# Sharing the per-tile edge counting between the Vector and Scalar engines, and moving the FFN feature extraction earlier in the quarter loop

A Trainium2 kernel in raw Bass, reviewed for correctness before it was run.

## The reference

~~~python
import numpy as np
import jax
import jax.numpy as jnp
def _softmax(x, axis=-1):
    return jax.nn.softmax(x, axis=axis)
def _gelu(x):
    return jax.nn.gelu(x, approximate=True)
def _silu(x):
    return jax.nn.silu(x)
def _sigmoid(x):
    return jax.nn.sigmoid(x)
def _layernorm(x, axis=-1, eps=1e-05):
    m = jnp.mean(x, axis=axis, keepdims=True)
    v = jnp.var(x, axis=axis, keepdims=True)
    return (x - m) / jnp.sqrt(v + eps)
def _scatter_add(tgt, idx, src, axis=0):
    return tgt.at[idx].add(src)
def _segment_sum(src, seg, n):
    return jax.ops.segment_sum(src, seg, n)
kernel_name = 'mk_gnn_ffn_d1_gnn_r8_0d09bc'
def setup_inputs(seed: int=0):
    np.random.seed(seed)
    _w = jnp.asarray
    def _rec_inputs():
        import jax
        import jax.numpy as jnp
        _gk = jax.random.key(seed)
        x = -0.000125 + 0.9999 * jax.random.normal(jax.random.fold_in(_gk, 1), (8192, 512), jnp.float32)
        src = jax.random.randint(jax.random.fold_in(_gk, 2), (131072,), 0, 8192, jnp.int32)
        dst = jax.random.randint(jax.random.fold_in(_gk, 3), (131072,), 0, 8192, jnp.int32)
        _o = jnp.argsort(dst, stable=True)
        src = src[_o]
        dst = dst[_o]
        edge_weight = jax.random.uniform(jax.random.fold_in(_gk, 12), (131072,), jnp.float32, 0.0, 0.999998)
        return (x, src, dst, edge_weight)
    x, src, dst, edge_weight = _rec_inputs()
    def _L0_gnn_setup():
        import jax, jax.numpy as jnp
        import numpy as np
        N_NODES = 8192
        N_EDGES = 65536
        FEAT_DIM = 512
        EMBED_DIM = 512
        key = jax.random.key(seed)
        k1, k2, k3, k4, k5 = jax.random.split(key, 5)
        x = jax.random.normal(k1, (N_NODES, FEAT_DIM), dtype=jnp.float32)
        limit = float(np.sqrt(6.0 / (EMBED_DIM + FEAT_DIM)))
        weight = jax.random.uniform(k2, (EMBED_DIM, FEAT_DIM), dtype=jnp.float32, minval=-limit, maxval=limit)
        row = jax.random.randint(k3, (N_EDGES,), 0, N_NODES, dtype=jnp.int64)
        col = jax.random.randint(k4, (N_EDGES,), 0, N_NODES, dtype=jnp.int64)
        vals = jax.random.uniform(k5, (N_EDGES,), dtype=jnp.float32)
        return {'x': x, 'weight': weight, 'row': row, 'col': col, 'vals': vals}
    _L0_gnn_all = _L0_gnn_setup()
    _L0_gnn_in = {k: v for k, v in _L0_gnn_all.items() if k in ('weight',)}
    del _L0_gnn_all
    def _L0_ffn_setup():
        import jax, jax.numpy as jnp
        import numpy as np
        MARK_AX = 0
        OP_MUL = 1
        OPCODE_BASE = 2
        ALU_LO, ALU_HI = (64, 80)
        AX_CARRY_LO, AX_CARRY_HI = (96, 112)
        OUTPUT_LO, OUTPUT_HI = (128, 144)
        NIB_A, NIB_B, RESULT, OP_START = (0, 1, 2, 3)
        GE_DIM = 160
        N_POS = 8
        N_LAYERS = 7
        OPCODE = 27
        def _decode_nibble(x16):
            return jnp.argmax(x16 > 0.5, axis=-1).astype(x16.dtype)
        key = jax.random.key(seed)
        k1, k2, k3 = jax.random.split(key, 3)
        x_bd = jax.random.uniform(k1, (4, 1024, 512), dtype=jnp.float32)
        W = jax.random.normal(k2, (N_LAYERS, GE_DIM, GE_DIM), dtype=jnp.float32) * 0.05
        b = jax.random.normal(k3, (N_LAYERS, GE_DIM), dtype=jnp.float32) * 0.01
        return {'x_bd': x_bd, 'W': W, 'b': b}
    _L0_ffn_all = _L0_ffn_setup()
    _L0_ffn_in = {k: v for k, v in _L0_ffn_all.items() if k in ('W', 'b')}
    del _L0_ffn_all
    return {'x': x, 'src': src, 'dst': dst, 'edge_weight': edge_weight, 'L0_gnn_weight': _L0_gnn_in['weight'], 'L0_ffn_W': _L0_ffn_in['W'], 'L0_ffn_b': _L0_ffn_in['b']}
def reference(x, src, dst, edge_weight, L0_gnn_weight, L0_ffn_W, L0_ffn_b):
    import jax
    import jax.numpy as jnp
    def _L0_gnn_ref(x, weight, row, col, vals):
        import jax, jax.numpy as jnp
        import numpy as np
        N_NODES = 8192
        N_EDGES = 65536
        FEAT_DIM = 512
        EMBED_DIM = 512
        h = jnp.einsum('nf,ef->ne', x, weight)
        msgs = vals[:, None] * h[col]
        out = jax.ops.segment_sum(msgs, row, num_segments=N_NODES)
        return out
    def _L0_ffn_ref(x_bd, W, b):
        import jax, jax.numpy as jnp
        import numpy as np
        MARK_AX = 0
        OP_MUL = 1
        OPCODE_BASE = 2
        ALU_LO, ALU_HI = (64, 80)
        AX_CARRY_LO, AX_CARRY_HI = (96, 112)
        OUTPUT_LO, OUTPUT_HI = (128, 144)
        NIB_A, NIB_B, RESULT, OP_START = (0, 1, 2, 3)
        GE_DIM = 160
        N_POS = 8
        N_LAYERS = 7
        OPCODE = 27
        def _decode_nibble(x16):
            return jnp.argmax(x16 > 0.5, axis=-1).astype(x16.dtype)
        B, S, D = x_bd.shape
        mask = (x_bd[..., MARK_AX] >= 0.5) & (x_bd[..., OP_MUL] >= 0.5)
        a_lo = _decode_nibble(x_bd[..., ALU_LO:ALU_LO + 16])
        a_hi = _decode_nibble(x_bd[..., ALU_HI:ALU_HI + 16])
        b_lo = _decode_nibble(x_bd[..., AX_CARRY_LO:AX_CARRY_LO + 16])
        b_hi = _decode_nibble(x_bd[..., AX_CARRY_HI:AX_CARRY_HI + 16])
        op_val = x_bd[..., OPCODE_BASE + OPCODE]
        x_ge = jnp.zeros((B, S, N_POS, GE_DIM), dtype=x_bd.dtype)
        x_ge = x_ge.at[..., 0, NIB_A].set(a_lo)
        x_ge = x_ge.at[..., 1, NIB_A].set(a_hi)
        x_ge = x_ge.at[..., 0, NIB_B].set(b_lo)
        x_ge = x_ge.at[..., 1, NIB_B].set(b_hi)
        x_ge = x_ge.at[..., :, OP_START + OPCODE].set(op_val[..., None])
        h = x_ge
        for i in range(N_LAYERS):
            h = jnp.einsum('bspd,ed->bspe', h, W[i]) + b[i]
            if i < N_LAYERS - 1:
                h = jax.nn.relu(h)
        res_lo = jnp.clip(jnp.round(h[..., 0, RESULT]), 0, 15).astype(jnp.int32)
        res_hi = jnp.clip(jnp.round(h[..., 1, RESULT]), 0, 15).astype(jnp.int32)
        m = mask[..., None].astype(x_bd.dtype)
        add_lo = 2.0 * jax.nn.one_hot(res_lo, 16, dtype=x_bd.dtype) * m
        add_hi = 2.0 * jax.nn.one_hot(res_hi, 16, dtype=x_bd.dtype) * m
        out = x_bd.at[..., OUTPUT_LO:OUTPUT_LO + 16].add(add_lo)
        out = out.at[..., OUTPUT_HI:OUTPUT_HI + 16].add(add_hi)
        return out
    x = x + _L0_gnn_ref(_layernorm(x, axis=-1), L0_gnn_weight, src, dst, edge_weight)
    x = x + _L0_ffn_ref(_layernorm(x, axis=-1)[None], L0_ffn_W, L0_ffn_b)[0]
    return x
_drawn_inputs = setup_inputs
def setup_inputs(seed=0):
    import zlib
    import numpy as np
    out = dict(_drawn_inputs(seed))
    spreads = {}
    factors = {}
    for name, (base, spread) in spreads.items():
        noise = np.random.default_rng([zlib.crc32(name.encode()), seed]).standard_normal(out[name].shape)
        drawn = base * np.exp(spread * noise) if base else spread * noise
        out[name] = jnp.asarray(drawn.astype(out[name].dtype))
    for name, factor in factors.items():
        out[name] = (out[name] * factor).astype(out[name].dtype)
    return out
~~~

## The kernel before

This version passed the check below.

Parts that the change does not touch are left out, as marked.

~~~python
from contextlib import ExitStack
import concourse.bass as bass
from concourse import mybir
F32 = mybir.dt.float32
F32R = mybir.dt.float32r
I32 = mybir.dt.int32
BF16 = mybir.dt.bfloat16
ALU = mybir.AluOpType
ACT = mybir.ActivationFunctionType
AX_X = mybir.AxisListType.X
def gnn_ffn(nc, x, src, dst, edge_weight, gnn_w, ffn_w, ffn_b, out):
    P = 128
    N, D = x.shape
    E = src.shape[0]
    T = N // P
    COLS = E // P
    CHUNKS = COLS + T
    BLK = 16
    ROWS = CHUNKS * P
    KD = D // P
    REC = 3
    Q = 8
    S_ITERS = COLS // (4 * Q)
    RING = 8
    PART = 4
    LAG = PART - 1
    AGG = 4
    LOADS = 8
    L, G = ffn_w.shape[0], ffn_w.shape[1]
    GH = G // 2
    GP = 96
    LH = L - 2
    NT = 4
    QUARTERS = 4
    QT = T // QUARTERS
    SLOTS = QT * P
    GROUPS = QT // NT
    FIRST_PACK = 2
    GS = 256
    PASSES = SLOTS // GS
    MARK_AX, OP_MUL, OPVAL = 0, 1, 2 + 27
    IN_A, IN_B, IN_OP, RESULT = 0, 1, 3 + 27, 2
    NIB0, OUT0 = 64, 128
    EPS = 1e-5
    MAGIC = float(3 << 22)
    ZW = 272
    assert CHUNKS % (2 * BLK) == 0 and S_ITERS * 2 == T
    ctx = ExitStack()
    with ctx:
        def sb(name, shape, dt=F32):
            return ctx.enter_context(nc.sbuf_tensor(name, shape, dt))
        def sem(name):
            return ctx.enter_context(nc.semaphore(name))
        h_dram = nc.dram_tensor("h_rows", [N, D], F32, kind="Internal").ap()
        rec_dram = nc.dram_tensor("edge_records", [ROWS, REC], F32, kind="Internal").ap()
        x1 = sb("x1", [P, T, D])
        REGION = 12352
        region = sb("region", [P, REGION])
        at = [0]
        def carve(n, dt=F32):
            at[0] += n
            assert at[0] <= REGION, at[0]
            v = region[:, at[0] - n:at[0]]
            return v if dt == F32 else v.bitcast(dt)
        src_i = carve(COLS, I32)
        dst_i = carve(COLS, I32)
        weight = carve(COLS)
        tile_f = carve(COLS)
        local_i = carve(COLS, I32)
        w_load = carve(KD * D).rearrange("p (k f) -> p k f", k=KD)
        wT = carve(KD * D).rearrange("p (k f) -> p k f", k=KD)
        tail = carve(4 * D)
        xn = tail[:, 0:D]
        xnT = tail[:, D:2 * D].rearrange("p (k n) -> p k n", k=KD)
        h_out = tail[:, 2 * D:4 * D].rearrange("p (s f) -> p s f", s=2)
        junk = tail[:, 0:COLS].bitcast(BF16).rearrange("p (s t) -> p s t", s=2)
        is_first = tail[0:T, 0:CHUNKS]
        iota_c = carve(CHUNKS)[0:T, :]
        src_f = h_out.rearrange("p s f -> p (s f)")
        tile_i = w_load.rearrange("p k f -> p (k f)")[:, 0:COLS].bitcast(I32)
        gathered = region[:, 0:RING * D].rearrange("p (s f) -> p s f", s=RING)
        hi = sb("hi", [P, PART, D], F32R)
        lo = sb("lo", [P, PART, D], F32R)
        onehot = sb("onehot", [P, PART, P], F32R)
        at[0] = 0
        slot_hot = carve(QT * P).rearrange("p (t n) -> p t n", t=QT)
        nib = carve(QT * 64).rearrange("p (t j) -> p t j", t=QT)
        hot = carve(NT * 2 * 16).rearrange("p (t s j) -> p t s j", t=NT, s=2)
        picks = carve(3 * QT).rearrange("p (t c) -> p t c", t=QT)
        mark_axis = carve(QT).rearrange("p (t c) -> p t c", t=QT)
        f_top = carve(QT * 4).rearrange("p (t g) -> p t g", t=QT)
        f_val = carve(QT * 4).rearrange("p (t g) -> p t g", t=QT)
        marked = carve(T)
        place = carve(T)
        all_sd = carve(T)
        all_rstd = carve(T)
        all_mean = carve(T)
        gain = carve(T)
        shift = carve(T)
        f_in = carve(T * 5).rearrange("p (t c) -> p t c", t=T)
        assert at[0] >= RING * D
        both = carve(SLOTS + P)
        packed = both[0:GP, :]
        f_res = both[GP:GP + 1, 0:4 * GS].rearrange("p (s n) -> p s n", s=2)
        answer = carve((SLOTS + P) // 2)[0:1, :].bitcast(BF16)
        all_fwT = carve(2 * LH * 2 * GP)[0:GP, :]
        fwT = all_fwT.rearrange("p (h l e) -> p h l e", h=2, l=LH)
        all_fw_in = carve(4 * GP)[0:GP, :]
        fw_in = all_fw_in.rearrange("p (s e) -> p s e", s=2)
        act_f = carve(4 * 2 * GS)[0:GP, :].rearrange("p (b h n) -> p b h n", b=2, h=2)
        fw_load = act_f.rearrange("p b h n -> p (b h n)")[0:GH, 0:2 * LH * G].rearrange("p (h l d) -> p h l d", h=2, l=LH)
        junk_b = carve(D // 2).bitcast(BF16)
        iota_t = sb("iota_t", [P, T])
        iota_p = sb("iota_p", [P, P])
        ident = sb("ident", [P, P])
        before = sb("before", [P, P])
        ones = sb("ones", [P, P])
        zeros = sb("zeros", [P, ZW])
        below = sb("below", [P, T + 1])
        count = sb("count", [P, T])
        counter = sb("counter", [P, 2, T])
        hit = sb("hit", [P, 2, T])
        tot_i = sb("tot_i", [T, 2], I32)
        n_chunks = sb("n_chunks", [T, 2])
        first = sb("first", [T, 1])
        first_diag = sb("first_diag", [T, T])
        flags = sb("flags", [1, CHUNKS + 8], I32)
        rank_f = sb("rank_f", [P, 4 * Q])
        rank_i = sb("rank_i", [P, 4 * Q], I32)
        row_a = sb("row_a", [P, 4 * Q], I32)
        row_b = sb("row_b", [P, 4 * Q], I32)
        row_c = sb("row_c", [P, 4 * Q], I32)
        row = sb("row", [P, 4 * Q], I32)
        rec = sb("rec", [P, 4 * Q, REC])
        stats = sb("stats", [P, 6])
        mv = sb("mv", [P, 2])
        sd = sb("sd", [P, 1])
        rstd = sb("rstd", [P, 1])
        eps = sb("eps", [P, 1])
        meta = sb("meta", [P, 2, BLK, REC])
        all_sum = sb("all_sum", [P, T])
        all_sq = sb("all_sq", [P, T])
        neg_mean = sb("neg_mean", [P, 1])
        f_twice = sb("f_twice", [P, NT])
        upto = sb("upto", [1, QT + 1])
        rev = sb("rev", [P, 64])
        starts = sb("starts", [1, QUARTERS, QT + 4], I32)
        filled = sb("filled", [1, 1])
        active = sb("active", [1, QUARTERS, PASSES], I32)
        zero_row = sb("zero_row", [1, QT])
        f_both = sb("f_both", [P, NT])
        f_both_i = sb("f_both_i", [P, 3, NT], I32)
        f_pair = sb("f_pair", [P, NT, 2])
        ones_b = sb("ones_b", [1, P], BF16)
        bias = sb("bias", [GP, 2, L - 1])
        fw_out = sb("fw_out", [GP, 2])
        b_out = sb("b_out", [1, 1])
        psum = ctx.enter_context(nc.psum_tensor("psum", [P, 8 * D], F32))
        def bank(i, n=1):
            return psum[:, i * D:(i + n) * D]
        s_src, s_dst, s_wt, s_w = sem("src_loaded"), sem("dst_loaded"), sem("weight_loaded"), sem("w_loaded")
        s_x = [sem(f"x_loaded{i}") for i in range(LOADS)]
        s_fill = sem("records_cleared")
        s_const = sem("constants")
        s_v = sem("vector_steps")
        s_cnt = sem("counted")
        s_tot = sem("totals")
        s_nch = sem("chunks_per_tile")
        s_first = sem("first_chunks")
        s_diag = sem("first_diag_ready")
        s_base = sem("group_bases")
        s_isf = sem("is_first_ready")
        s_flagm = sem("flags_summed")
        s_flags = sem("flags_ready")
        s_wtr, s_wev = sem("w_transposed"), sem("w_evacuated")
        s_split = sem("edges_split")
        s_rank = sem("rank_steps")
        s_row = sem("rows_ready")
        s_rec = sem("records_ready")
        s_scat = [sem(f"scattered{q}") for q in range(4)]
        s_var, s_sd, s_xn = sem("variance"), sem("deviation"), sem("normalised")
        s_tr, s_tev, s_mm, s_hev = sem("transposed"), sem("xnT_ready"), sem("multiplied"), sem("h_evacuated")
        s_hst = [sem(f"h_stored{u}") for u in range(2)]
        s_meta = [sem(f"meta_loaded{u}") for u in range(2)]
        s_gat = [sem(f"rows_gathered{k}") for k in range(RING)]
        s_hi = sem("hi_ready")
        s_op = sem("operands_ready")
        s_done = sem("chunks_summed")
        s_aggfree = sem("agg_banks_free")
        s_x1 = sem("x1_ready")
        s_st = sem("ln_steps")
        s_conv = sem("row_steps")
        s_fw, s_fin, s_fb = sem("ffn_w_loaded"), sem("ffn_in_loaded"), sem("ffn_b_loaded")
        s_fz = sem("ffn_in_cleared")
        s_fwt, s_fwe = sem("ffn_w_transposed"), sem("ffn_w_evacuated")
        s_ev = sem("tile_steps")
        s_norm = sem("normalise_steps")
        s_gain = sem("gain_and_shift_ready")
        s_alldev = sem("all_deviations")
        s_seq = sem("place_steps")
        s_y = sem("outputs_but_one_hots")
        s_ln = sem("feature_steps")
        s_mark = sem("marks_ready")
        s_rank2 = sem("quarter_ranked")
        s_place = sem("quarter_placed")
        s_hotf = sem("slot_hots_ready")
# ... lines 207 to 218 left out
        def wait_apart(eng, *waits):
            for _, register, step_by in waits:
                eng.reg_add(register, register, step_by)
            eng.wait_ge(s_const, 8)
            for semaphore, register, _ in waits:
                eng.wait_ge(semaphore, register)
# ... lines 225 to 232 left out
        def normalise(eng, h):
# ... lines 234 to 240 left out
            eng.wait_ge(s_norm, 2 * h + 1)
            eng.tensor_tensor(picks, picks, wide(all_rstd, 3), ALU.mult)
            eng.tensor_tensor(nib, nib, wide(all_rstd, 64), ALU.mult).then_inc(s_norm, 1)
        @block.sync
        def _(sp):
# ... lines 246 to 248 left out
            for i in range(LOADS):
                n = T // LOADS
                sp.dma_start(x1[:, i * n:(i + 1) * n, :],
                             x[i * n * P:(i + 1) * n * P, :].rearrange("(t p) f -> p t f", p=P)).then_inc(s_x[i], 16)
            sp.wait_ge(s_const, 8)
            for i in range(ROWS * REC // P // ZW):
                sp.dma_start(rec_dram.rearrange("(p r) c -> p (r c)", p=P)[:, i * ZW:(i + 1) * ZW],
                             zeros[:, :]).then_inc(s_fill, 16)
            sp.wait_ge(s_split, 4)
            sp.dma_start(w_load, gnn_w.rearrange("(k p) f -> p k f", p=P)).then_inc(s_w, 16)
            with sp.Fori(0, S_ITERS) as it:
# ... lines 260 to 271 left out
            with nc.allow_non_contiguous_dma(reason="columns of the first layer, and the biases: a few hundred words"):
# ... lines 273 to 276 left out
                for h in range(2):
                    e = slice(h * GH, (h + 1) * GH)
                    sp.dma_start(bias[0:GH, h, :], ffn_b[0:L - 1, e].rearrange("l e -> e l")).then_inc(s_fb, 16)
                    sp.dma_start(fw_out[0:GH, h:h + 1], ffn_w[L - 1, RESULT:RESULT + 1, e].rearrange("a e -> e a")
                                 ).then_inc(s_fb, 16)
# ... lines 282 to 293 left out
        def _(pool):
            pool.memset(zeros[:, :], 0.0).then_inc(s_const, 1)
            pool.iota(iota_t[:, :], [[1, T]], base=0, channel_multiplier=0,
                      allow_small_or_imprecise_dtypes=True).then_inc(s_const, 1)
            pool.iota(iota_p[:, :], [[1, P]], base=0, channel_multiplier=0,
                      allow_small_or_imprecise_dtypes=True).then_inc(s_const, 1)
            pool.iota(iota_c, [[1, CHUNKS]], base=0, channel_multiplier=0,
                      allow_small_or_imprecise_dtypes=True).then_inc(s_const, 1)
            pool.iota(rev[:, :], [[0, 4], [-1, 16]], base=16, channel_multiplier=0,
                      allow_small_or_imprecise_dtypes=True).then_inc(s_const, 1)
            pool.memset(ones[:, :], 1.0).then_inc(s_const, 1)
            pool.wait_ge(s_const, 6)
            pool.affine_select(out=before[:, :], in_=ones[:, :], compare_op=ALU.is_gt, fill=0.0, base=0,
                               pattern=[[1, P]], channel_multiplier=-1).then_inc(s_const, 1)
            pool.affine_select(out=ident[:, :], in_=ones[:, :], compare_op=ALU.is_equal, fill=0.0, base=0,
                               pattern=[[1, P]], channel_multiplier=-1).then_inc(s_const, 1)
            pool.wait_ge(s_fill, 16 * (ROWS * REC // P // ZW))
            quarters, quarters_too = counters(pool, "rows_wanted", "records_wanted")
            with pool.Fori(0, S_ITERS):
                for q in range(4):
                    wait_apart(pool, (s_row, quarters, 1), (s_rec, quarters_too, 1))
                    for j in range(q * Q, q * Q + Q):
                        pool.indirect_dma_start(rec_dram, bass.IndirectOffsetOnAxis(ap=row[:, j:j + 1], axis=0),
                                                rec[:, j, :], None).then_inc(s_scat[q], 16)
            for u in range(2):
                pool.wait_ge(s_hst[u], 16 * S_ITERS)
            slots, *blocks = counters(pool, "slots_wanted", "even_block_wanted", "odd_block_wanted")
            with pool.Fori(0, CHUNKS // (2 * BLK)):
                for u in range(2):
                    for j in range(BLK):
                        loaded = [(s_meta[u], blocks[u], 16)] if j == 0 else []
                        wait_apart(pool, (s_op, slots, 1), *loaded)
                        pool.indirect_dma_start(
                            gathered[:, j % RING, :], None, h_dram,
                            bass.IndirectOffsetOnAxis(ap=meta[:, u, j, 0:1].bitcast(I32), axis=0),
                        ).then_inc(s_gat[j % RING], 16)
            for h in range(QUARTERS):
                pool.wait_ge(s_mark, h + 1)
                if h + 1 < QUARTERS:
                    normalise(pool, h + 1)
                for n in range(h * QT, (h + 1) * QT):
                    pool.tensor_scalar(x1[:, n, :], x1[:, n, :], gain[:, n:n + 1], shift[:, n:n + 1],
                                       ALU.mult, ALU.add).then_inc(s_y, 1)
        @block.scalar
        def _(act):
            act.preload_act_table(ACT.Sqrt)
            for k in range(KD):
                act.wait_ge(s_wtr, k + 1)
                act.activation(wT[:, k, :], bank(k), ACT.Copy).then_inc(s_wev, 1)
            act.wait_ge(s_split, 4)
            act.wait_ge(s_dst, 16)
            act.wait_ge(s_wt, 16)
            def sort_round(it):
                for u in range(2):
                    for q in (2 * u, 2 * u + 1):
                        at_least(act, s_scat[q], it * (16 * Q))
                        c = bass.ds((it * 4 + q) * Q, Q)
                        r = rec[:, q * Q:(q + 1) * Q, :]
                        act.activation(r[:, :, 0].bitcast(I32), dst_i[:, c], ACT.Copy)
                        act.activation(r[:, :, 1], local_i[:, c], ACT.Copy)
                        act.activation(r[:, :, 2], weight[:, c], ACT.Copy).then_inc(s_rec, 1)
                    n = it * 2 + (u + 1)
                    act.wait_ge(s_var, n)
                    act.activation(sd[:, :], mv[:, 1:2], ACT.Sqrt, bias=eps[:, 0:1]).then_inc(s_sd, 1)
                    act.wait_ge(s_tr, n)
                    act.activation(xnT.rearrange("p k n -> p (k n)"), bank(4), ACT.Copy).then_inc(s_tev, 1)
                    act.wait_ge(s_mm, n)
                    at_least(act, s_hst[u], it * 16)
                    act.activation(h_out[:, u, :], bank(5), ACT.Copy).then_inc(s_hev, 1)
            sort_round(0)
            with act.Fori(1, S_ITERS) as it:
                sort_round(it)
            act.wait_ge(s_fwt, 1)
            for l in range(LH):
                for h in range(2):
                    last = act.activation(fwT[0:GH, h, l, :].rearrange("p (s e) -> p s e", s=2)[:, :, 0:GH],
                                          psum[0:GH, l * D + h * G:l * D + (h + 1) * G].rearrange("p (s e) -> p s e", s=2),
                                          ACT.Copy)
                last.then_inc(s_fwe, 1)
            tile, added, steps = counters(act, "tile", "tiles_added", "stat_steps")
            act.reg_mov(added, AGG)
            def add_tile():
                n = act.snap(tile, min_val=0, max_val=T - 1)
                a = x1[:, bass.ds(n, 1), :].rearrange("p a f -> p (a f)")
                act.activation(a, psum[:, bass.ds((n % AGG) * D, D)], ACT.Copy, accum_out=all_sum[:, bass.ds(n, 1)]
                               ).then_inc(s_aggfree, 1)
                wait_apart(act, (s_aggfree, added, 1))
                act.activation(neg_mean[:, :], all_sum[:, bass.ds(n, 1)], ACT.Copy, scale=-1.0 / D).then_inc(s_ev, 1)
                wait_apart(act, (s_ev, steps, 1))
                act.activation(junk_b, a, ACT.Square, bias=neg_mean[:, 0:1], accum_out=all_sq[:, bass.ds(n, 1)]
                               ).then_inc(s_ev, 1)
                act.reg_add(steps, steps, 1)
# ... lines 386 to 404 left out
            act.wait_ge(s_ev, 2 * T)
            act.activation(all_sd[:, :], all_sq[:, :], ACT.Sqrt, bias=eps[:, 0:1], scale=1.0 / D).then_inc(s_alldev, 1)
            act.wait_ge(s_fb, 16 * 5)
            base = [ctx.enter_context(act.register(f"abase{i}")) for i in range(NT)]
# ... lines 409 to 418 left out
            def layers_of_pass(between):
                for l in range(L - 1):
                    act.reg_add(layers, layers, 1)
                    for e in range(2):
                        act.wait_ge(s_fs[e], layers)
                        act.activation(act_f[:, l % 2, e, :], bank(2 * (l % 2) + e)[0:GP, :], ACT.Relu,
                                       bias=bias[:, e, l:l + 1]).then_inc(s_fa[e], 1)
                    if l in between:
                        pack_tiles(*between[l])
            for g in range(GROUPS):
                pack_tiles(0, g)
            for h in range(QUARTERS):
                act.reg_load(go, active[0:1, h, 1:2])
                with act.If_ne(go, 0):
                    with act.Fori(1, PASSES) as g:
                        act.reg_load(go, active[0:1, h, bass.ds(g, 1)])
                        with act.If_ne(go, 0):
                            layers_of_pass({})
                layers_of_pass({FIRST_PACK + g: (h + 1, g) for g in range(GROUPS)} if h + 1 < QUARTERS else {})
        @block.vector
        def _(dve):
            steps = [0]
            def step(ins):
                steps[0] += 1
                ins.then_inc(s_v, 1)
                dve.wait_ge(s_v, steps[0])
            dve.memset(eps[:, :], EPS)
            dve.memset(below[:, 0:1], 0.0)
            dve.memset(below[:, T:T + 1], float(COLS))
            step(dve.memset(flags[:, :], 0))
            dve.wait_ge(s_src, 16)
            dve.tensor_copy(src_f, src_i).then_inc(s_split, 1)
            dve.tensor_scalar(tile_i, src_i, 7, None, ALU.arith_shift_right).then_inc(s_split, 1)
            dve.tensor_scalar(local_i, src_i, P - 1, None, ALU.bitwise_and).then_inc(s_split, 1)
            dve.wait_ge(s_split, 2)
            dve.tensor_copy(tile_f, tile_i).then_inc(s_split, 1)
            for b in range(1, T):
                if b >= 3:
                    dve.wait_ge(s_cnt, b - 2)
                dve.tensor_scalar(junk[:, b % 2, :], src_f, float(b * P), None, ALU.is_lt, ALU.add,
                                  accum_out=below[:, b:b + 1]).then_inc(s_cnt, 1)
            dve.wait_ge(s_cnt, T - 1)
            dve.tensor_tensor(count[:, :], below[:, 1:T + 1], below[:, 0:T], ALU.subtract).then_inc(s_cnt, 1)
            dve.wait_ge(s_tot, 1)
            step(dve.tensor_scalar(tot_i[:, 0:1], bank(6)[0:T, 0:1], float(P - 1), None, ALU.add))
            step(dve.tensor_scalar(tot_i[:, 1:2], tot_i[:, 0:1], 7, None, ALU.arith_shift_right))
            dve.tensor_scalar(n_chunks[:, 0:1], tot_i[:, 1:2], 1.0, None, ALU.max).then_inc(s_nch, 1)
            dve.wait_ge(s_first, 1)
            step(dve.tensor_copy(first[:, :], bank(6)[0:T, 64:65]))
            dve.tensor_scalar(first_diag[:, :], ident[0:T, 0:T], first[:, 0:1], float(P),
                              ALU.mult, ALU.mult).then_inc(s_diag, 1)
            dve.tensor_scalar(is_first, iota_c, first[:, 0:1], None, ALU.is_equal).then_inc(s_isf, 1)
            dve.wait_ge(s_base, 1)
            step(dve.tensor_copy(counter[:, 0, :], bank(7)[:, 0:T]))
            dve.wait_ge(s_flagm, 1)
            dve.tensor_copy(flags[:, LAG + 1:CHUNKS + LAG], psum[0:1, 1:CHUNKS]).then_inc(s_flags, 1)
            dve.wait_ge(s_flags, 1)
            dve.wait_ge(s_split, 4)
            for i in range(LOADS):
                dve.wait_ge(s_x[i], 16)
            ln_wanted, = counters(dve, "ln_steps_wanted")
            def sort_round(it):
                for u in range(2):
                    for q in (2 * u, 2 * u + 1):
                        for j in range(Q):
                            a, b = j % 2, 1 - j % 2
                            t = tile_f[:, bass.ds(it * (4 * Q) + (q * Q + j), 1)]
                            at_least(dve, s_rank, it * (8 * Q) + 2 * (q * Q + j))
                            dve.scalar_tensor_tensor(hit[:, a, :], iota_t[:, :], t, counter[:, a, :], ALU.is_equal,
                                                     ALU.mult, accum_out=rank_f[:, q * Q + j:q * Q + j + 1]
                                                     ).then_inc(s_rank, 1)
                            dve.scalar_tensor_tensor(counter[:, b, :], iota_t[:, :], t, counter[:, a, :],
                                                     ALU.is_equal, ALU.add).then_inc(s_rank, 1)
                        s = slice(q * Q, (q + 1) * Q)
                        dve.wait_ge(s_rank, it * (8 * Q) + 2 * (q + 1) * Q)
                        base = (it * 4 + q) * 5
# ... lines 495 to 516 left out
                    dve.tensor_scalar(xn, x1[:, bass.ds(n, 1), :].rearrange("p a f -> p (a f)"), mv[:, 0:1],
                                      rstd[:, 0:1], ALU.subtract, ALU.mult).then_inc(s_xn, 1)
                    dve.wait_ge(s_xn, n + 1)
            sort_round(0)
# ... lines 521 to 527 left out
            dve.wait_ge(s_hst[1], 16 * S_ITERS)
            for cleared in (packed, answer, all_fwT, all_fw_in, bias.rearrange("p h l -> p (h l)"), fw_out[:, :]):
                dve.memset(cleared, 0.0).then_inc(s_fz, 1)
            with dve.Fori(0, CHUNKS // RING) as it:
                for k in range(RING):
# ... lines 533 to 537 left out
                    dve.scalar_tensor_tensor(lo[:, k % PART, :], gathered[:, k, :], m[:, 2:3],
                                             hi[:, k % PART, :].bitcast(F32), ALU.mult, ALU.subtract)
                    dve.tensor_scalar(onehot[:, k % PART, :], iota_p[:, :], m[:, 1:2], None,
                                      ALU.is_equal).then_inc(s_op, 1)
# ... lines 542 to 551 left out
            dve.wait_ge(s_alldev, 1)
            dve.tensor_scalar(all_mean[:, :], all_sum[:, :], 1.0 / D, None, ALU.mult)
            dve.reciprocal(all_rstd[:, :], all_sd[:, :]).then_inc(s_ev, 1)
            dve.wait_ge(s_ev, 2 * T + 1)
            dve.tensor_scalar(gain[:, :], all_rstd[:, :], 1.0, None, ALU.add).then_inc(s_gain, 1)
            dve.scalar_tensor_tensor(shift[:, :], all_mean[:, :], -1.0, all_rstd[:, :], ALU.mult, ALU.mult
                                     ).then_inc(s_gain, 1)
            dve.wait_ge(s_gain, 2)
            feature_steps, = counters(dve, "feature_steps_wanted")
            def again(ins):
                ins.then_inc(s_ln, 1)
                dve.reg_add(feature_steps, feature_steps, 1)
                dve.wait_ge(s_ln, feature_steps)
            def find_features(h):
                t = slice(h * QT, (h + 1) * QT)
                dve.wait_ge(s_norm, 2 * h + 2)
                dve.tensor_scalar(mark_axis, picks[:, :, 0:1], 0.5, None, ALU.is_ge)
                done(dve.scalar_tensor_tensor(nib, nib, 0.5, rev[:, :].unsqueeze(1).to_broadcast([P, QT, 64]),
                                              ALU.is_gt, ALU.mult))
                dve.scalar_tensor_tensor(marked[:, t].unsqueeze(2), picks[:, :, 1:2], 0.5, mark_axis, ALU.is_ge, ALU.mult)
                dve.tensor_copy(f_in[:, t, 4:5], picks[:, :, 2:3])
                done(dve.tensor_reduce(f_top, nib.rearrange("p t (g j) -> p t g j", g=4), AX_X, ALU.max))
                done(dve.tensor_scalar(f_val, f_top, -1.0, 16.0, ALU.mult, ALU.add))
                dve.scalar_tensor_tensor(f_in[:, t, 0:4], f_top, 0.0, f_val, ALU.is_gt, ALU.mult).then_inc(s_mark, 1)
                dve.wait_ge(s_mark, h + 1)
            def place_quarter(h):
                t = slice(h * QT, (h + 1) * QT)
                dve.wait_ge(s_rank2, h + 1)
                done(dve.scalar_tensor_tensor(place[:, t], bank(7)[:, 0:QT], 1.0, marked[:, t], ALU.add, ALU.mult))
                done(dve.tensor_scalar(place[:, t], place[:, t], -1.0, None, ALU.add))
                done(dve.tensor_tensor_scan(upto[:, 1:QT + 1], bank(7)[0:1, QT:2 * QT], zero_row[:, :], 0.0, ALU.add, ALU.add))
                done(dve.tensor_copy(starts[:, h, 0:QT + 1], upto[:, :]))
                done(dve.tensor_scalar(filled[:, :], upto[:, QT:QT + 1], 1.0 / GS, None, ALU.mult))
                dve.tensor_scalar(active[:, h, :], iota_p[0:1, 0:PASSES], filled[:, 0:1], None, ALU.is_lt
                                  ).then_inc(s_place, 1)
# ... lines 587 to 596 left out
            def answers(h):
                def one_pass(slots):
                    dve.reg_add(pass_no, pass_no, 1)
                    dve.wait_ge(s_res, pass_no)
                    again(dve.tensor_scalar(f_res[:, 0, :], bank(4)[0:1, :], b_out[:, 0:1], MAGIC, ALU.add, ALU.add))
                    again(dve.tensor_scalar(f_res[:, 1, :], f_res[:, 0, :], MAGIC, 0.0, ALU.subtract, ALU.max))
                    again(dve.tensor_scalar(f_res[:, 0, :], f_res[:, 1, :], 15.0, None, ALU.min))
                    again(dve.scalar_tensor_tensor(answer[:, slots], f_res[:, 0, GS:2 * GS], 16.0,
                                                   f_res[:, 0, 0:GS], ALU.mult, ALU.add))
                    dve.memset(f_res[:, 1, 0:1], 0.0).then_inc(s_rese, 1)
                dve.reg_load(go, active[0:1, h, 1:2])
# ... lines 608 to 610 left out
                        with dve.If_ne(go, 0):
                            one_pass(bass.ds(g * GS, GS))
                one_pass(slice(0, GS))
                dve.memset(f_res[:, 1, 1:2], 0.0).then_inc(s_quarter, 1)
            def add_hots(h):
                with dve.Fori(0, GROUPS) as g:
                    t = bass.ds(g * NT + h * QT, NT)
                    dve.wait_ge(s_sp, g + (h * GROUPS + 1))
                    for i in range(NT):
                        p = place[:, bass.ds(g * NT + (h * QT + i), 1)]
                        last = dve.scalar_tensor_tensor(junk_b[:, i * P:(i + 1) * P], iota_p[:, :], p,
                                                        bank(6)[:, i * P:(i + 1) * P], ALU.is_equal, ALU.mult,
                                                        accum_out=f_both[:, i:i + 1])
                    last.then_inc(s_spe, 1)
                    dve.wait_ge(s_spe, g + (h * GROUPS + 1))
                    again(dve.tensor_copy(f_both_i[:, 0, :], f_both[:, :]))
                    dve.tensor_scalar(f_both_i[:, 1, :], f_both_i[:, 0, :], 15, None, ALU.bitwise_and)
                    dve.tensor_scalar(f_twice[:, :], marked[:, t], 2.0, None, ALU.mult)
                    again(dve.tensor_scalar(f_both_i[:, 2, :], f_both_i[:, 0, :], 4, None, ALU.arith_shift_right))
                    again(dve.tensor_copy(f_pair.rearrange("p t s -> p s t"), f_both_i[:, 1:3, :]))
                    again(dve.tensor_tensor(hot.rearrange("p t s j -> p (t s) j"),
                                            iota_p[:, 0:16].unsqueeze(1).to_broadcast([P, 2 * NT, 16]),
                                            f_pair.rearrange("p t s -> p (t s)").unsqueeze(2).to_broadcast([P, 2 * NT, 16]),
                                            ALU.is_equal))
                    again(dve.tensor_tensor(hot.rearrange("p t s j -> p t (s j)"), hot.rearrange("p t s j -> p t (s j)"),
                                            f_twice[:, :].unsqueeze(2).to_broadcast([P, NT, 32]), ALU.mult))
                    dve.wait_ge(s_y, g * NT + (h * QT + NT))
                    dve.tensor_tensor(x1[:, t, OUT0:OUT0 + 32], x1[:, t, OUT0:OUT0 + 32],
                                      hot.rearrange("p t s j -> p t (s j)"), ALU.add).then_inc(s_hot, 1)
                    dve.wait_ge(s_hot, g + (h * GROUPS + 1))
            normalise(dve, 0)
            find_features(0)
            place_quarter(0)
            slot_hots(0)
            for h in range(QUARTERS):
                if h + 1 < QUARTERS:
                    find_features(h + 1)
                    place_quarter(h + 1)
                    slot_hots(h + 1)
                if h:
                    add_hots(h - 1)
                answers(h)
            add_hots(QUARTERS - 1)
        @block.tensor
        def _(pe):
            pe.wait_ge(s_const, 8)
            pe.wait_ge(s_w, 16)
            for k in range(KD):
                for j in range(KD):
                    last = pe.transpose(bank(k)[:, j * P:(j + 1) * P], w_load[:, j, k * P:(k + 1) * P], ident[:, :])
                last.then_inc(s_wtr, 1)
            pe.wait_ge(s_cnt, T)
            pe.matmul(bank(6)[0:T, 0:1], count[:, :], ones[:, 0:1], start=True, stop=True).then_inc(s_tot, 1)
            pe.wait_ge(s_nch, 1)
            pe.matmul(bank(6)[0:T, 64:65], before[0:T, 0:T], n_chunks[:, 0:1], start=True, stop=True).then_inc(s_first, 1)
            pe.wait_ge(s_diag, 1)
            pe.matmul(bank(7)[:, 0:T], before[:, :], count[:, :], start=True, stop=False)
            pe.matmul(bank(7)[:, 0:T], ones[0:T, :], first_diag[:, :], start=False, stop=True).then_inc(s_base, 1)
            pe.wait_ge(s_isf, 1)
            pe.wait_ge(s_wev, KD)
            for c in range(0, CHUNKS, D):
                e = min(CHUNKS, c + D)
                last = pe.matmul(psum[0:1, c:e], ones[0:T, 0:1], is_first[:, c:e], start=True, stop=True)
            last.then_inc(s_flagm, 1)
            with pe.Fori(0, T) as n:
                pe.wait_ge(s_xn, n + 1)
                for k in range(KD):
                    last = pe.transpose(bank(4)[:, k * P:(k + 1) * P], xn[:, k * P:(k + 1) * P], ident[:, :])
                last.then_inc(s_tr, 1)
                pe.wait_ge(s_tev, n + 1)
                for k in range(KD):
                    last = pe.matmul(bank(5), xnT[:, k, :], wT[:, k, :], start=(k == 0), stop=(k == KD - 1))
                last.then_inc(s_mm, 1)
            pe.wait_ge(s_flags, 1)
            pe.wait_ge(s_hev, T)
            pe.wait_ge(s_fw, 32)
            for l in range(LH):
                for d in range(2):
                    for e in range(2):
                        o = l * D + d * G + e * GH
                        last = pe.transpose(psum[0:GH, o:o + GH], fw_load[:, e, l, d * GH:(d + 1) * GH],
                                            ident[0:GH, 0:GH])
            last.then_inc(s_fwt, 1)
            pe.wait_ge(s_fwe, LH)
            pe.matmul(bank(0), ident[:, :], x1[:, 0, :], start=True, stop=False, skip_group_check=True
                      ).then_inc(s_done, PART)
# ... lines 697 to 779 left out
            for g in range(GROUPS):
                pack_tiles(0, g)
            for h in range(QUARTERS):
                pe.wait_ge(s_pke, (h + 1) * QT)
                pe.reg_load(go, active[0:1, h, 1:2])
# ... lines 785 to 789 left out
                def between(l):
                    if l == 0 and h + 1 < QUARTERS:
                        rank_quarter(h + 1)
                    if h and 0 <= l - FIRST_PACK < GROUPS:
                        spread_tiles(h - 1, l - FIRST_PACK)
                    if h + 1 < QUARTERS and 0 <= l - FIRST_PACK < GROUPS:
                        pack_tiles(h + 1, l - FIRST_PACK)
                one_pass(slice(0, GS), between)
            for g in range(GROUPS):
                spread_tiles(QUARTERS - 1, g)
_INS = ["x", "src", "dst", "edge_weight", "L0_gnn_weight", "L0_ffn_W", "L0_ffn_b"]
def kernel(**inputs):
# ... lines 802 to 807 left out
    for name in _INS:
        a = _np.ascontiguousarray(inputs[name])
        arrays[f"in_{name}"] = a
        args.append(nc.dram_tensor(f"in_{name}", a.shape, _mybir.dt.from_np(a.dtype), kind="ExternalInput").ap())
    args.append(nc.dram_tensor("out_0", inputs["x"].shape, _mybir.dt.float32, kind="ExternalOutput").ap())
# ... lines 813 to 816 left out
~~~

## The change

The 63 threshold counts that locate each node tile's edges all ran on the Vector engine at the start of the kernel. The change leaves thresholds 1 to 27 there and gives 28 to 63 to the idle Scalar engine, which sums `Sign(src - 128*b + 0.5)` along the row and lets Vector turn the sum back into a count. Scratch for this is borrowed from buffers needed only later (`wT`, `all_sum`, `all_sq`). In the FFN, `find_features` runs one step further ahead, so that it fills the wait before `answers` rather than delaying `place_quarter`.

~~~diff
--- before.py
+++ after.py
@@ -14,8 +14,9 @@
     E = src.shape[0]
     T = N // P
     COLS = E // P
     CHUNKS = COLS + T
+    SPLIT = 28
     BLK = 16
     ROWS = CHUNKS * P
     KD = D // P
     REC = 3
@@ -73,8 +74,9 @@
         xn = tail[:, 0:D]
         xnT = tail[:, D:2 * D].rearrange("p (k n) -> p k n", k=KD)
         h_out = tail[:, 2 * D:4 * D].rearrange("p (s f) -> p s f", s=2)
         junk = tail[:, 0:COLS].bitcast(BF16).rearrange("p (s t) -> p s t", s=2)
+        junk_a = wT.rearrange("p k f -> p (k f)")[:, 0:COLS].bitcast(BF16).rearrange("p (s t) -> p s t", s=2)
         is_first = tail[0:T, 0:CHUNKS]
         iota_c = carve(CHUNKS)[0:T, :]
         src_f = h_out.rearrange("p s f -> p (s f)")
         tile_i = w_load.rearrange("p k f -> p (k f)")[:, 0:COLS].bitcast(I32)
@@ -139,8 +141,9 @@
         eps = sb("eps", [P, 1])
         meta = sb("meta", [P, 2, BLK, REC])
         all_sum = sb("all_sum", [P, T])
         all_sq = sb("all_sq", [P, T])
+        threshold, sign_sum = all_sum, all_sq
         neg_mean = sb("neg_mean", [P, 1])
         f_twice = sb("f_twice", [P, NT])
         upto = sb("upto", [1, QT + 1])
         rev = sb("rev", [P, 64])
@@ -168,8 +171,9 @@
         s_nch = sem("chunks_per_tile")
         s_first = sem("first_chunks")
         s_diag = sem("first_diag_ready")
         s_base = sem("group_bases")
+        s_thr, s_sign = sem("thresholds_ready"), sem("signs_summed")
         s_isf = sem("is_first_ready")
         s_flagm = sem("flags_summed")
         s_flags = sem("flags_ready")
         s_wtr, s_wev = sem("w_transposed"), sem("w_evacuated")
@@ -335,8 +339,15 @@
                     pool.tensor_scalar(x1[:, n, :], x1[:, n, :], gain[:, n:n + 1], shift[:, n:n + 1],
                                        ALU.mult, ALU.add).then_inc(s_y, 1)
         @block.scalar
         def _(act):
+            act.wait_ge(s_split, 4)
+            act.wait_ge(s_thr, 1)
+            for b in range(SPLIT, T):
+                if b >= SPLIT + 2:
+                    act.wait_ge(s_sign, b - SPLIT - 1)
+                act.activation(junk_a[:, b % 2, :], src_f, ACT.Sign, bias=threshold[:, b:b + 1],
+                               accum_out=sign_sum[:, b:b + 1]).then_inc(s_sign, 1)
             act.preload_act_table(ACT.Sqrt)
             for k in range(KD):
                 act.wait_ge(s_wtr, k + 1)
                 act.activation(wT[:, k, :], bank(k), ACT.Copy).then_inc(s_wev, 1)
@@ -451,14 +462,18 @@
             dve.tensor_scalar(tile_i, src_i, 7, None, ALU.arith_shift_right).then_inc(s_split, 1)
             dve.tensor_scalar(local_i, src_i, P - 1, None, ALU.bitwise_and).then_inc(s_split, 1)
             dve.wait_ge(s_split, 2)
             dve.tensor_copy(tile_f, tile_i).then_inc(s_split, 1)
-            for b in range(1, T):
+            dve.wait_ge(s_const, 8)
+            dve.tensor_scalar(threshold[:, :], iota_t[:, :], -float(P), 0.5, ALU.mult, ALU.add).then_inc(s_thr, 1)
+            for b in range(1, SPLIT):
                 if b >= 3:
                     dve.wait_ge(s_cnt, b - 2)
                 dve.tensor_scalar(junk[:, b % 2, :], src_f, float(b * P), None, ALU.is_lt, ALU.add,
                                   accum_out=below[:, b:b + 1]).then_inc(s_cnt, 1)
-            dve.wait_ge(s_cnt, T - 1)
+            dve.wait_ge(s_sign, T - SPLIT)
+            dve.tensor_scalar(below[:, SPLIT:T], sign_sum[:, SPLIT:T], -0.5, COLS / 2, ALU.mult, ALU.add).then_inc(s_cnt, 1)
+            dve.wait_ge(s_cnt, SPLIT)
             dve.tensor_tensor(count[:, :], below[:, 1:T + 1], below[:, 0:T], ALU.subtract).then_inc(s_cnt, 1)
             dve.wait_ge(s_tot, 1)
             step(dve.tensor_scalar(tot_i[:, 0:1], bank(6)[0:T, 0:1], float(P - 1), None, ALU.add))
             step(dve.tensor_scalar(tot_i[:, 1:2], tot_i[:, 0:1], 7, None, ALU.arith_shift_right))
@@ -641,15 +656,17 @@
             normalise(dve, 0)
             find_features(0)
             place_quarter(0)
             slot_hots(0)
+            find_features(1)
             for h in range(QUARTERS):
                 if h + 1 < QUARTERS:
-                    find_features(h + 1)
                     place_quarter(h + 1)
                     slot_hots(h + 1)
                 if h:
                     add_hots(h - 1)
+                if h + 2 < QUARTERS:
+                    find_features(h + 2)
                 answers(h)
             add_hots(QUARTERS - 1)
         @block.tensor
         def _(pe):
@@ -658,9 +675,9 @@
             for k in range(KD):
                 for j in range(KD):
                     last = pe.transpose(bank(k)[:, j * P:(j + 1) * P], w_load[:, j, k * P:(k + 1) * P], ident[:, :])
                 last.then_inc(s_wtr, 1)
-            pe.wait_ge(s_cnt, T)
+            pe.wait_ge(s_cnt, SPLIT + 1)
             pe.matmul(bank(6)[0:T, 0:1], count[:, :], ones[:, 0:1], start=True, stop=True).then_inc(s_tot, 1)
             pe.wait_ge(s_nch, 1)
             pe.matmul(bank(6)[0:T, 64:65], before[0:T, 0:T], n_chunks[:, 0:1], start=True, stop=True).then_inc(s_first, 1)
             pe.wait_ge(s_diag, 1)
~~~

## The check

The check is the build for the chip, then a run in the instruction-level simulator with its race detector on. The run must end, and the outputs must be finite and agree with the reference within bounds. The ways it can end:

A. it passes
B. a data race: two accesses to the same memory (SBUF, PSUM or DRAM) that nothing orders, a PSUM bank conflict among them
C. a semaphore race: a wait that different increments can meet, or an increment or clear that is not ordered with a wait and can change what the wait sees
D. deadlock or hang: instructions wait on each other for ever, whether the build finds the cycle, the simulator stops, or the run times out
E. NaN or inf turns up in an output or on the way
F. wrong values: finite, but they differ from the reference by more than the check allows
G. a read of memory that was never written or still holds another tile's data, or an access out of bounds
H. the build refuses the kernel: no space, an operand or instruction that the hardware rules do not allow, or a check of the builder such as low-precision accumulation
I. the chip stops the program with an error

## The review, before the run

Sizes: T = 64, COLS = 1024, CHUNKS = 1088, D = 512, KD = 4, SPLIT = 28.

**Scratch `junk_a` over `wT` (least trusted).** `junk_a` is the first 1024 words of `wT`. Slot 0 is words 0..511, exactly `wT[:, 0, :]`; slot 1 is words 512..1023, exactly `wT[:, 1, :]`.
- Inside the loop, reuse is ordered by `act.wait_ge(s_sign, b - SPLIT - 1)`. At b = 30 it waits for 1; at b = 63 it waits for 34, which covers b = 28..61.
- Signs 62 (slot 0) and 63 (slot 1) are never waited for by Scalar. Only Vector waits for 36.
- Scalar next runs `act.activation(wT[:, k, :], bank(k), ACT.Copy)` behind `act.wait_ge(s_wtr, k + 1)`.
- `s_wtr` comes from the PE transposes, which wait for `s_const` and `s_w`. The DMA behind `s_w` waits only for `s_const` 8 and `s_split` 4. Nothing in that chain follows `s_sign` 35 or 36; the PE waits on `s_cnt` only after the transposes.
- So `wT[:, 0, :]` against sign 62, and `wT[:, 1, :]` against sign 63, are write-after-write pairs with no semaphore between them.

The one remaining defence is that both writes sit on one in-order engine. The existing code does not rely on that. Vector's own `junk` uses two slots with `dve.wait_ge(s_cnt, b - 2)`. `answers` ends with memsets of `f_res[:, 1, 0:1]` and then `f_res[:, 1, 1:2]`, two different words. Every visible same-engine reuse on Vector and Scalar is covered by a wait. `preload_act_table` stands between the two writes but carries no semaphore. A wait for `s_sign` 36 before the copies would close this.

**`src_f` (`h_out`).** Scalar reads it after `s_split` 4. `is_first` spans tail words 0..1087 and overlaps its first 64 words, but Vector has waited for `s_sign` 36 by then. Scalar's later `h_out` write follows `s_mm`, which depends on its own later `s_tev`. Safe.

**`threshold` and `sign_sum` (`all_sum`, `all_sq`).** Scalar waits for `s_thr` before reading `threshold`. Vector waits for `s_sign` 36 = T - SPLIT before reading columns 28..63, all of them written. `add_tile` overwrites both much later, and its `accum_out` replaces the old value, because these buffers had no initial write before the change. Safe.

**Counts.** `s_cnt` gets 27 from the loop and 1 from the conversion, which makes 28, and Vector waits for SPLIT. `count` makes it 29, and the PE waits for SPLIT + 1. `s_const` reaches 8 from Pool alone. Scalar's signs need only Vector, and Vector's wait needs only the signs. No cycle.

**Numerics.** The argument src - 128b + 0.5 is exact and never zero. The sum is COLS - 2·lt, so -0.5·sum + 512 = lt, exact in fp32. The bf16 output is discarded and the sum is fp32. A `Sign` activation with a [P,1] bias and an `accum_out` has the same form as the existing `Square`.

**Quarter reordering.**
- `find_features(h)` still follows `place_quarter(h-1)` and `slot_hots(h-1)`, so bank 7 and `slot_hot` keep their order even if the PE leans on `s_mark`.
- `nib` and `picks` are handed to Pool by `s_mark` and returned by `s_norm`.
- `marked` and `f_in` are sliced by quarter; `f_top`, `f_val` and `mark_axis` are finished before the next use.
- The early call waits on Pool only, and the visible Pool steps need only `s_mark` and `s_norm`, never `answers`. `place_quarter(h+1)` still precedes `answers(h)`. No new deadlock seen.

Chances: A 31%, B 57%, C 3%, D 3%, E 1%, F 2%, G 1%, H 2%, I 0%.

Forecast: B

## The result

The version failed with a data race.

~~~text
RaceCondition: Single-core race (core 0)
WRITE(region) without proper synchronization with prior op WRITE(region) which is Activation instruction #35, but this WRITE is only synchronized with Activation instructions through #34.
Prior Instruction I-690 : ACT Activation wait:S[signs_summed]>=33 out=[dt.bfloat16@region_set+14336:[[24704, 128], [1, 1024]], dt.float32@all_sq_set+62:[[64, 128], [1, 1]]] in=[dt.float32@region_set+10240:[[12352, 128], [1, 1024]], dt.float32@all_sum_set+62:[[64, 128], [1, 1]], 1, 0] func=ActivationFunctionType.Sign  update:S[signs_summed]++1
Current Instruction I-695 : ACT Activation wait:S[w_transposed]>=1 out=[dt.float32@region_set+7168:[[12352, 128], [1, 512]]] in=[dt.float32@psum_set:[[4096, 128], [1, 512]], 0, 1, 0] func=ActivationFunctionType.Copy  update:S[w_evacuated]++1
~~~

## The repair

A later version passed the same check. Against the failing version:

~~~diff
--- before.py
+++ after.py
@@ -341,18 +341,19 @@
         @block.scalar
         def _(act):
             act.wait_ge(s_split, 4)
             act.wait_ge(s_thr, 1)
             for b in range(SPLIT, T):
                 if b >= SPLIT + 2:
                     act.wait_ge(s_sign, b - SPLIT - 1)
                 act.activation(junk_a[:, b % 2, :], src_f, ACT.Sign, bias=threshold[:, b:b + 1],
                                accum_out=sign_sum[:, b:b + 1]).then_inc(s_sign, 1)
+            act.wait_ge(s_sign, T - SPLIT)
             act.preload_act_table(ACT.Sqrt)
             for k in range(KD):
                 act.wait_ge(s_wtr, k + 1)
                 act.activation(wT[:, k, :], bank(k), ACT.Copy).then_inc(s_wev, 1)
             act.wait_ge(s_split, 4)
             act.wait_ge(s_dst, 16)
             act.wait_ge(s_wt, 16)
             def sort_round(it):
                 for u in range(2):
~~~

## Why

**The fault.** `junk_a` is a view of the first 1024 words of `wT`, split into two bf16 slots of 512 words each. Slot 0 covers the same words as `wT[:, 0, :]`, and slot 1 the same words as `wT[:, 1, :]`. Scalar writes throw-away `Sign` outputs into these slots. It then writes the real weights to the same words with `act.activation(wT[:, k, :], bank(k), ACT.Copy)`. No wait on Scalar's own last results stands between the two.

**The prior write.**
- Its second output is `all_sq_set+62`. Since `sign_sum` is `all_sq` and the column is `b`, this is b = 62.
- Its wait is 33, and `b - SPLIT - 1` = 62 - 28 - 1 = 33.
- It is the 35th sign, because b = 28 is the first.
- Its output starts at bf16 element 14336 of `region`, which is word 7168. Five carves of 1024 words and `w_load` of 2048 words come first, so word 7168 is where `wT` begins. Since 62 is even, the slot is 0.

**The current write.** It starts at fp32 word 7168, is 512 words long and waits for `w_transposed` >= 1. That is the copy with k = 0, into `wT[:, 0, :]`.

**Why "through #34".** The last wait on `s_sign` that Scalar makes before the copy is in the trip b = 63, for 63 - 28 - 1 = 34. That proves signs 1 to 34, which are b = 28 to 61.

The copy's own wait adds nothing. `s_wtr` comes from the PE transposes, which wait for `s_const` and `s_w`. The weight load behind `s_w` waits for `s_split` 4. None of these follows the signs. Vector does wait for all 36, but in this version nothing carries that knowledge to Scalar before the copies.

Sign 36 (b = 63, slot 1) stands in the same relation to `wT[:, 1, :]`. The tool stopped at the first pair, so no run reports the second.

**The repair.** The diff is the single line `act.wait_ge(s_sign, T - SPLIT)` after the loop. The semaphore gets exactly 64 - 28 = 36 increments, one per sign. The value 36 can therefore be met only when every sign has completed, including the last in each slot. Both pairs are ordered by it, and all four copies come after it in Scalar's program.

The line is a true ordering, so it cures the race by the checker's rule. It cannot block for ever, because Scalar waits only for instructions that it has already issued and whose own waits are met. The later version passed with every other line of the change kept. The Sign arithmetic, the new `s_cnt` totals and the reordered `find_features` calls thus had no part in the failure.

**Not settled.** No run shows wrong values from the failing version. The result does not say whether the two writes could really land out of order.

## On a chip

Harm on a chip is not shown: the two writes come from one engine, which the Trainium skill's "PSUM — Partial Sum Buffer" describes as a strict FIFO, and in the code sign 63 and `preload_act_table` stand between sign 62 and the copy. The skill's "VectorE: DVE Perf Modes" reports stale same-engine reads without a semaphore, including a ScalarE accumulator output used by the next instruction, but gives no measurement of two writes to the same bytes. If a late `Sign` output did land after the copy, it would leave junk in `wT` and spoil the matmuls that read it.

## The review in hindsight

The review forecast B and named the pair that the tool reported: sign 62 in slot 0 against `wT[:, 0, :]`.

The deciding step was to ask what the last wait inside the loop proves: "at b = 63 it waits for 34, which covers b = 28..61". From there it saw that signs 62 and 63 were left open. It then traced `s_wtr` back through the transposes, `s_w` and `s_split`, to show that the copy's own wait says nothing about them.

The remaining question was whether two writes by one in-order engine need a semaphore at all. The review settled it by looking at how the passing code treats such reuse, citing the two-slot `junk` and the two different words that the memsets in `answers` write. That was the right evidence to use. It still left A at 31%, reasonable while only that habit of the code spoke for the checker's rule.

It also proposed the wait for `s_sign` 36 that the later version contains, and the points it marked safe held in the passing run.

## What to carry to other kernels

When a loop rotates scratch through N slots and waits N trips behind, the loop's own waits leave its last N writes unproven when it ends. Before the same engine reuses those bytes, look for a wait on the full count, and trace the next instruction's own wait back to see whether it implies that count. When scratch is borrowed from a buffer that is filled later, compute both ranges in words and pair the last scratch write in each slot with the first real write there. Here the race detector did not accept program order on the Scalar engine as an ordering between two writes.
